# A change to a kernel

A Trainium2 kernel in raw Bass. Each change is traced through the code before it is run; then its result is given, and at the end why.

## The inputs

The reference program's inputs, by name, type and shape:

~~~text
x: float32 [32, 256, 128]
adj: float32 [32, 256, 256]
L0_gnn_w_se: float32 [3, 128]
L0_gnn_b_se: float32 [3]
L0_gnn_conv1_w: float32 [128, 128, 1]
L0_gnn_bn1_g: float32 [128]
L0_gnn_bn1_b: float32 [128]
L0_gnn_bn1_m: float32 [128]
L0_gnn_bn1_v: float32 [128]
L0_gnn_conv2_w: float32 [128, 128, 17]
L0_gnn_bn2_g: float32 [128]
L0_gnn_bn2_b: float32 [128]
L0_gnn_bn2_m: float32 [128]
L0_gnn_bn2_v: float32 [128]
L0_gnn_w_msg: float32 [128, 128]
L0_gnn_b_msg: float32 [128]
L0_gnn_w_ih: float32 [384, 256]
L0_gnn_b_ih: float32 [384]
L0_gnn_w_hh: float32 [384, 128]
L0_gnn_b_hh: float32 [384]
~~~

## The kernel

This version passes the check below. Parts that the changes do not touch are left out, as marked.

~~~python
import concourse.bass as bass
from concourse import mybir
from contextlib import ExitStack
P = 128
N_BATCH, N_NODE = 32, 256
STEP_B = 4
STEP_TOK = STEP_B * N_NODE
STEPS = N_BATCH // STEP_B
TILES = STEP_TOK // P
# ... lines 10 to 16 stand in the diff
NVEC = 14
def gnn_layer(nc, x_tok, x_chan, mask_t, vec_col, vec_row, msg_row, w1, w2, wg, wm, out):
    f32, f32r = mybir.dt.float32, mybir.dt.float32r
    ALU, ACT, AX = mybir.AluOpType, mybir.ActivationFunctionType, mybir.AxisListType
    ctx = ExitStack()
    with ctx:
        def sb(name, shape, dt=f32):
            return ctx.enter_context(nc.sbuf_tensor(name, shape, dt))
        def sem(name):
# ... lines 26 to 44 stand in the diff
        tmp_c = sb("tmp_c", [P, 2])
        minus_half = sb("minus_half", [P, P])
# ... lines 47 to 65 stand in the diff
        sq_el = sb("sq_el", [P, TILES, 3])
        sq, sq_a = sb("sq", [P, TILES, 1]), sb("sq_a", [P, TILES, 1])
        nsq_hi = sb("nsq_hi", [P, TILES, 1], f32r)
        se_parts = sb("se_parts", [P, TILES, 2, 3])
# ... lines 70 to 100 stand in the diff
        dve_set = sem("dve_set")
        w_ready = sem("w_ready")
# ... lines 103 to 115 stand in the diff
        PF, PM = 6, 5
        class Step:
            def __init__(self, j, c):
                self.j, self.c = j, c
            def __add__(self, d):
                return Step(self.j, self.c + d)
            def par(self):
                return self.c % 2
            def n(self):
                return self.j * 2 + self.c
            def after(self, per, k):
                return self.j * (2 * per) + (self.c * per + k)
            def load(self):
                return self.j * 16 + 16 * (self.c // 2 + 1)
# ... lines 130 to 134 left out
                body(Step(j, 1), True, True)
            body(Step((STEPS - 2) // 2, 0), True, False)
            body(Step((STEPS - 2) // 2, 1), False, False)
        def past(eng, semaphore, value):
            if not isinstance(value, int) or value > 0:
# ... lines 140 to 152 stand in the diff
            load_x(first)
# ... lines 154 to 179 stand in the diff
        @block.gpsimd
        def _(pool):
            chain = [0]
            def link(ins):
# ... lines 184 to 190 stand in the diff
            pool.memset(quarter[:], 0.25).then_inc(pool_set, 1)
            chain[0] = 5
            one3 = ones32[:, 0:3 * TILES].rearrange("p (t c) -> p t c", c=3)
            minus_one1, quarter1 = minus_one[:].unsqueeze(2), quarter[:].unsqueeze(2)
            link(pool.memset(ident[:], 0.0))
            link(pool.affine_select(out=ident[:], in_=ident[:], compare_op=ALU.not_equal, fill=1.0, base=0,
                                    pattern=[[-1, P]], channel_multiplier=1))
            link(pool.memset(feat[:], 0.0))
            link(pool.memset(feat[:, :, 12:14], 1.0))
            link(pool.memset(feat[:, :, 46:48], 1.0))
            def factors(s):
# ... lines 202 to 206 left out
                past(pool, ft_mm, s.after(2, 0))
                pool.wait_ge(se_act, s.after(3, 3))
                pool.tensor_tensor(se_hi[:], se[:], one3, ALU.mult)
                done(pool.tensor_tensor(sq_el[:], se[:], se[:], ALU.mult))
                pool.tensor_tensor(se_parts[:, :, 1, :], se[:], se_hi[:].bitcast(f32), ALU.subtract)
                pool.tensor_scalar(se_parts[:, :, 0, :], se_hi[:].bitcast(f32), 1.0, 0.0, ALU.mult, ALU.add)
                done(pool.tensor_tensor(sq_a[:], sq_el[:, :, 0:1], sq_el[:, :, 1:2], ALU.add))
# ... lines 214 to 216 left out
                for r in range(2):
                    pool.tensor_scalar(feat[:, :, 6 * r:6 * r + 6], pt, 1.0, 0.0, ALU.mult, ALU.add)
                    pool.tensor_scalar(feat[:, :, 32 + 6 * r:35 + 6 * r], se_parts[:, :, r, :], 2.0, 0.0, ALU.mult, ALU.add)
                    last = pool.tensor_scalar(feat[:, :, 35 + 6 * r:38 + 6 * r], se_parts[:, :, 1 - r, :], 2.0, 0.0, ALU.mult, ALU.add)
# ... lines 221 to 225 left out
                pool.tensor_scalar(feat[:, :, 45:46], sq_a[:], -1.0, 0.0, ALU.mult, ALU.add).then_inc(pf, 1)
            def moments(s):
# ... lines 228 to 234 left out
                pool.tensor_tensor(mo_sum[:], stats[:, :, 1:2], stats[:, :, 4:5], ALU.add)
                pool.tensor_tensor(mo_dif[:], stats[:, :, 1:2], stats[:, :, 4:5], ALU.subtract)
                done(pool.tensor_tensor(mo_dev[:], stats[:, :, 2:3], stats[:, :, 5:6], ALU.add))
                pool.tensor_tensor(mo_sq[:], mo_dif[:], mo_dif[:], ALU.mult)
                pool.tensor_scalar(mo_dev[:], mo_dev[:], 1.0 / P, EPS, ALU.mult, ALU.add)
                done(pool.tensor_scalar(mean[:], mo_sum[:], 0.5, 0.0, ALU.mult, ALU.add))
                done(pool.tensor_tensor(mo_sq[:], mo_sq[:], quarter1, ALU.mult))
                done(pool.tensor_tensor(mo_dev[:], mo_dev[:], mo_sq[:], ALU.add))
                pool.tensor_tensor(rstd[:], mo_dev[:], minus_half[:, 0:TILES].unsqueeze(2), ALU.pow).then_inc(pm, 1)
            moments(Step(0, 0))
            pool.wait_ge(s_vec, 16)
            pool.tensor_scalar(scale_c[:], vcol[:, V_V1:V_V2 + 1:4], 1.0, EPS, ALU.mult, ALU.add).then_inc(pool_pow, 1)
            pool.wait_ge(pool_pow, 1)
            pool.tensor_tensor(scale_c[:], scale_c[:], minus_half[:, 0:2], ALU.pow).then_inc(pool_pow, 1)
            pool.wait_ge(s_row, 32)
            pool.tensor_scalar(scale_r[:], vrow[:, 1, :], 1.0, EPS, ALU.mult, ALU.add).then_inc(pool_pow, 1)
            pool.wait_ge(pool_pow, 3)
            pool.tensor_tensor(scale_r[:], scale_r[:], minus_half[:], ALU.pow).then_inc(pool_pow, 1)
            factors(Step(0, 0))
            moments(Step(0, 1))
            def body(i, front, norm):
                if norm:
                    moments(i + 2)
# ... lines 258 to 269 stand in the diff
            def norm_evac(s):
                for k in range(2):
                    act.wait_ge(tr_done, s.after(2, k + 1))
                    act.activation(h[s.par()][:, halves(k)], bank[B_FRONT[k]][:], ACT.Relu).then_inc(h_done, 1)
                    act.activation(h_hi[s.par()][:, halves(k)], bank[B_FRONT[k]][:], ACT.Relu).then_inc(hh_done, 1)
            def conv1_evac(s):
# ... lines 276 to 283 stand in the diff
                    act.wait_ge(ms_mm, s.after(3, q + 1))
                    v = bank[B_MSG[q]][:, 0:nt * MSGW].rearrange("p (t c) -> p t c", c=MSGW)
                    if q == 0:
                        past(act, pf, s.after(PF, 0))
                    act.activation(se[:, t0:t0 + nt, :], v[:, :, P:P + 3], ACT.Copy).then_inc(se_act, 1)
                    act.activation(msg[:, t0:t0 + nt, :], v[:, :, 0:P], ACT.Relu).then_inc(ms_act, 1)
            def factor_evac(s):
                for k in range(2):
                    act.wait_ge(ft_mm, s.after(2, k + 1))
                    act.activation(f_nb[0:16, halves(k)], bank[B_FRONT[k]][0:16, :], ACT.Copy)
                    act.activation(f_nd[0:16, halves(k)], bank[B_FRONT[k]][32:48, :], ACT.Copy).then_inc(ft_act, 1)
            def exps(s):
                for b in range(STEP_B):
                    act.wait_ge(di_mm, s.after(STEP_B, b + 1))
                    act.activation(aff[:, b, :], bank[B_DIST[b]][:], ACT.Exp).then_inc(exp_done, 1)
            def agg_evac(s):
# ... lines 300 to 337 stand in the diff
                cand_tanh(i, 0)
                gate_tanh(i, 1)
                cand_tanh(i, 1)
                if front:
# ... lines 342 to 344 left out
        def _(dve):
            chain = [0]
            def link(ins):
                chain[0] += 1
                ins.then_inc(dve_set, 1)
                dve.wait_ge(dve_set, chain[0])
            def norm_stats(s):
                dve.wait_ge(s_x[s.par()], s.load())
                past(dve, pm, s.after(PM, 0))
                for t in range(TILES):
                    last = dve.bn_stats(stats[:, t, :], xt[s.par()][:, t, :])
# ... lines 356 to 364 stand in the diff
                for k in range(2):
# ... lines 366 to 385 stand in the diff
                    dve.tensor_tensor(agg_lo[:, halves(k)], bank[B_AGG[k]][:], agg_hi[:, halves(k)].bitcast(f32),
                                      ALU.subtract).then_inc(agl_done, 1)
            def conv2_split(i, k):
                dve.wait_ge(xc_done, i.after(2, k + 1))
                dve.tensor_copy(xc_hi[:, halves(k)], xc[:, halves(k)]).then_inc(xch_done, 1)
                dve.wait_ge(xch_done, i.after(2, k + 1))
                dve.tensor_tensor(xc_lo[:, halves(k)], xc[:, halves(k)], xc_hi[:, halves(k)].bitcast(f32),
# ... lines 393 to 410 stand in the diff
            dve.wait_ge(s_vec, 16)
            dve.wait_ge(pool_pow, 2)
            link(dve.tensor_tensor(scale_c[:], scale_c[:], vcol[:, V_G1:V_G2 + 1:4], ALU.mult))
            link(dve.tensor_tensor(tmp_c[:], scale_c[:], vcol[:, V_M1:V_M2 + 1:4], ALU.mult))
            link(dve.tensor_tensor(bias_c[:, 0:2], vcol[:, V_B1:V_B2 + 1:4], tmp_c[:], ALU.subtract))
            link(dve.tensor_tensor(bias_c[:, 2:4], vcol[:, V_IR:V_IZ + 1], vcol[:, V_HR:V_HZ + 1], ALU.add))
            dve.tensor_copy(bias_c[:, 4:5], vcol[:, V_IN:V_IN + 1])
            link(dve.tensor_scalar(bias_c[:, 2:4], bias_c[:, 2:4], 0.5, None, ALU.mult))
            dve.wait_ge(s_w1, 16)
            link(dve.tensor_copy(w1_hi[:], w1_raw[:]))
            dve.tensor_tensor(w1_lo[:], w1_raw[:], w1_hi[:].bitcast(f32), ALU.subtract).then_inc(w_ready, 1)
# ... lines 422 to 448 stand in the diff
            dve.tensor_copy(bias_ghn[0:1, :], ghn_hi[0:1, :].bitcast(f32))
            dve.tensor_tensor(bias_ghn[32:33, :], ghn_row[32:33, :], ghn_hi[32:33, :].bitcast(f32), ALU.subtract).then_inc(w_ready, 1)
# ... lines 451 to 471 stand in the diff
                update(i, 0)
                candidate(i, 1)
                update(i, 1)
                if front:
# ... lines 476 to 478 left out
        def _(pe):
            def mm(out_, w, x, start, stop):
                return pe.matmul(out_, w, x, start=start, stop=stop)
            def products(terms):
                return [(w, x) for (wh, wl), (xh, xl) in terms for w, x in ((wh, xh), (wh, xl), (wl, xh))]
            def group(out_, terms, extra=()):
                pairs = list(extra) + products(terms)
                for q, (w, x) in enumerate(pairs):
                    last = mm(out_, w, x, q == 0, q == len(pairs) - 1)
                return last
            def transpose_x(s):
# ... lines 490 to 496 stand in the diff
                pe.wait_ge(hl_done, s.after(2, 2))
                for k in range(2):
                    group(bank[B_FRONT[k]][:], [((w1_hi[:], w1_lo[:]), (h_hi[p][:, halves(k)], h_lo[p][:, halves(k)]))])\
                        .then_inc(c1_mm, 1)
            def messages(s):
                for q, (t0, nt) in enumerate(MSG_LOTS):
                    mm(bank[B_MSG[q]][:, 0:nt * MSGW], ones[:, 0:P], bias_msg[:, 0:nt * MSGW], True, False)
                    for t in range(nt):
                        last = mm(bank[B_MSG[q]][:, t * MSGW:(t + 1) * MSGW], h[s.par()][:, (t0 + t) * P:(t0 + t + 1) * P],
                                  wm_sb[:], False, t == nt - 1)
                    last.then_inc(ms_mm, 1)
            def transpose_factors(s):
                pe.wait_ge(pf, s.after(PF, PF))
                pe.wait_ge(c1_act, s.after(2, 2))
                for k in range(2):
                    for t in range(TILES // 2):
                        last = pe.transpose(bank[B_FRONT[k]][:, t * P:(t + 1) * P], feat[:, k * TILES // 2 + t, :], ident[:])
                    last.then_inc(ft_mm, 1)
            def distances(s):
                for b in range(STEP_B):
                    pe.wait_ge(ft_act, s.after(2, b // 2 + 1 if b else 2))
                    for m in range(MT):
                        at = b * N_NODE
                        last = mm(bank[B_DIST[b]][:, m * N_NODE:(m + 1) * N_NODE], f_nb[:, at + m * P:at + (m + 1) * P],
                                  f_nd[:, at:at + N_NODE], True, True)
                    last.then_inc(di_mm, 1)
            def aggregate(s):
                pe.wait_ge(exp_done, s.after(STEP_B, STEP_B))
                for b in range(STEP_B):
                    pe.wait_ge(aff_done, s.after(STEP_B, b + 1))
                    for m in range(MT):
                        last = mm(bank[B_AGG[b // 2]][:, (b % 2) * N_NODE:(b % 2 + 1) * N_NODE], msg[:, b * MT + m, :],
# ... lines 529 to 560 stand in the diff
            pe.wait_ge(w_ready, 1)
            conv1(z)
            pe.wait_ge(s_wm, 16)
            pe.wait_ge(w_ready, 2)
            messages(z)
# ... lines 566 to 598 stand in the diff
def kernel(**inputs):
    import numpy as np
    import concourse.bacc as bacc
    from concourse import mybir
    from concourse.bass_utils import run_bass_kernel_spmd
    a = {k.replace("L0_gnn_", ""): np.asarray(v) for k, v in inputs.items()}
    x, adj = a["x"], a["adj"]
    vectors = np.concatenate([np.stack([a[n] for n in _VECTORS]), a["b_ih"].reshape(3, P), a["b_hh"].reshape(3, P)])
    w_ih, w_hh = a["w_ih"], a["w_hh"]
    arrays = {
        "x_tok": x.reshape(STEPS, TILES, P, P).transpose(0, 2, 1, 3),
        "x_chan": x.reshape(STEPS, STEP_TOK, P).transpose(0, 2, 1),
# ... lines 611 to 617 stand in the diff
        "wm": np.concatenate([a["w_msg"].T, a["w_se"].T, np.zeros((P, 1), np.float32)], axis=1),
    }
    arrays = {k: np.ascontiguousarray(v) for k, v in arrays.items()}
    nc = bacc.Bacc("TRN2", target_bir_lowering=False, num_devices=1)
    args = [nc.dram_tensor(n, v.shape, mybir.dt.from_np(v.dtype), kind="ExternalInput").ap() for n, v in arrays.items()]
    out = nc.dram_tensor("out", (STEPS, P, STEP_TOK), mybir.dt.float32, kind="ExternalOutput").ap()
    gnn_layer(nc, *args, out)
    r = run_bass_kernel_spmd(nc, [arrays], core_ids=[0])
    return r.results[0]["out"].transpose(0, 2, 1).reshape(N_BATCH, N_NODE, P)
~~~

## The check

Each version is built for the chip and then run in the instruction-level simulator with its race detector on. The run must end, and the outputs must be finite and agree with the reference within bounds. A version can fail by a data race, a semaphore race, a deadlock, NaN or inf, wrong values, a read of memory that it has not written, or a refusal by the build. The simulator fills memory that was never written with NaN and refuses most reads of bytes that still belong to an earlier tile. The race detector takes semaphore waits and drains, with what follows from them, as order. Queue order serves between TensorE's matmuls and transposes, except in the row-tile case below; on another engine it does not order a compute instruction's write after an earlier compute instruction's read, whatever the distance. It also counts as data races, when nothing orders them, two engines on one PSUM bank and 32-partition quadrant, reads included; two matmuls from different row tiles of one tiling mode into one bank and quadrant; and two Pool instructions in which different Q7 cores both read or both write the same 16 partitions, the cores being counted from each operand's start partition. A wait on an engine's compute instruction covers its earlier compute instructions. Most reads of SBUF or PSUM bytes last written under another tensor's name are refused, padding included.

## Change 1, to the kernel above

~~~diff
--- before.py
+++ after.py
@@ -10,7 +10,11 @@
 HALF = 512
 MT = N_NODE // P
 TAPS, PAD = 17, 8
-ROW = N_NODE + 2 * PAD
+ROW = N_NODE + 2 * PAD + 4
+QN = N_NODE // 4
+QROW = QN + 4
+SROW = 2 * QROW + 2
+NW2 = TAPS + 20
 MSGW = P + 4
 EPS = 1e-5
 (V_G1, V_B1, V_M1, V_V1, V_G2, V_B2, V_M2, V_V2, V_IR, V_IZ, V_IN, V_HR, V_HZ, V_HN) = range(14)
@@ -26,19 +30,19 @@
             return ctx.enter_context(nc.semaphore(name))
         vcol = sb("vcol", [P, NVEC])
         vrow = sb("vrow", [P, 3, P])
-        mrow = sb("mrow", [P, 3 * MSGW])
+        mrow = sb("mrow", [P, MSGW])
         w1_raw = sb("w1_raw", [P, P])
-        w2_raw = sb("w2_raw", [P, TAPS, P])
-        wg_raw = sb("wg_raw", [P, 3, 3 * P])
+        back = sb("back", [P, 12 * HALF])
+        w2_raw = back[:, 0:NW2 * P].rearrange("p (t c) -> p t c", c=P)
+        wg_raw = back[:, NW2 * P:(NW2 + 9) * P].rearrange("p (s c) -> p s c", s=3)
         wm_sb = sb("wm_sb", [P, MSGW])
         w1_hi, w1_lo = sb("w1_hi", [P, P], f32r), sb("w1_lo", [P, P], f32r)
-        w2_hi, w2_lo = sb("w2_hi", [P, TAPS, P], f32r), sb("w2_lo", [P, TAPS, P], f32r)
+        w2_hi, w2_lo = sb("w2_hi", [P, NW2, P], f32r), sb("w2_lo", [P, NW2, P], f32r)
         wg_hi, wg_lo = sb("wg_hi", [P, 3, 3 * P], f32r), sb("wg_lo", [P, 3, 3 * P], f32r)
         ident = sb("ident", [P, P])
         ident_r = sb("ident_r", [P, P], f32r)
         ones = sb("ones", [P, HALF], f32r)
-        ones32 = sb("ones32", [P, HALF])
-        zeros32 = sb("zeros32", [P, 2 * HALF])
+        ones32 = sb("ones32", [P, 3 * TILES])
         scale_r = sb("scale_r", [P, P])
         scale_c = sb("scale_c", [P, 2])
         bias_c = sb("bias_c", [P, 5])
@@ -47,19 +51,20 @@
         minus_one, quarter = sb("minus_one", [P, TILES]), sb("quarter", [P, TILES])
         ghn_row = sb("ghn_row", [P, P])
         ghn_hi = sb("ghn_hi", [P, P], f32r)
-        mrow_hi = sb("mrow_hi", [P, 3 * MSGW], f32r)
+        mrow_hi = sb("mrow_hi", [P, MSGW], f32r)
         bias_ghn = sb("bias_ghn", [P, P], f32r)
         bias_msg = sb("bias_msg", [P, 3 * MSGW], f32r)
         xt = [sb(f"xt{k}", [P, TILES, P]) for k in range(2)]
         stats = sb("stats", [P, TILES, 6])
         mo_sum, mo_dif, mo_dev, mo_sq, mean, rstd = (sb(n, [P, TILES, 1]) for n in ("mo_sum", "mo_dif", "mo_dev", "mo_sq", "mean", "rstd"))
-        xn = sb("xn", [P, TILES, P])
         h = [sb(f"h{k}", [P, STEP_TOK]) for k in range(2)]
         h_hi = [sb(f"h_hi{k}", [P, STEP_TOK], f32r) for k in range(2)]
         h_lo = [sb(f"h_lo{k}", [P, STEP_TOK], f32r) for k in range(2)]
-        c1 = sb("c1", [P, STEP_B, N_NODE])
-        c1_hi = [sb(f"c1_hi{k}", [P, STEP_B, ROW], f32r) for k in range(2)]
-        c1_lo = [sb(f"c1_lo{k}", [P, STEP_B, ROW], f32r) for k in range(2)]
+        c1 = sb("c1", [P, STEP_B, ROW])
+        half_dif = sb("half_dif", [P, 2, STEP_B, SROW])
+        quart_dif = sb("quart_dif", [P, 3, 2, STEP_B, QROW])
+        quart_hi = sb("quart_hi", [P, 3, 3, STEP_B, QROW], f32r)
+        quart_lo = sb("quart_lo", [P, 3, 3, STEP_B, QROW], f32r)
         msg = sb("msg", [P, TILES, P])
         se = sb("se", [P, TILES, 3])
         se_hi = sb("se_hi", [P, TILES, 3], f32r)
@@ -70,31 +75,30 @@
         feat = sb("feat", [P, TILES, P])
         f_nb = sb("f_nb", [P, STEP_TOK], f32r)
         f_nd = sb("f_nd", [P, STEP_TOK], f32r)
-        mask = [sb(f"mask{k}", [P, STEP_B, HALF]) for k in range(2)]
+        mask = sb("mask", [P, STEP_B, HALF])
         aff = sb("aff", [P, STEP_B, HALF])
         agg_hi, agg_lo = sb("agg_hi", [P, STEP_TOK], f32r), sb("agg_lo", [P, STEP_TOK], f32r)
-        xc = sb("xc", [P, STEP_TOK])
+        xc = back[:, 0:STEP_TOK]
+        tr, tz, cand, dif = ([back[:, (2 + 2 * q + k) * HALF:(3 + 2 * q + k) * HALF] for k in range(2)] for q in range(4))
+        rg = pre = tr
+        zd = upd = dif
+        p_sum, q_sum = back[:, 10 * HALF:11 * HALF], back[:, 11 * HALF:12 * HALF]
+        pp = sb("pp", [P, HALF // 2])
         xc_hi, xc_lo = sb("xc_hi", [P, STEP_TOK], f32r), sb("xc_lo", [P, STEP_TOK], f32r)
         res = [sb(f"res{k}", [P, STEP_TOK]) for k in range(2)]
-        tr = [sb(f"tr{k}", [P, HALF]) for k in range(2)]
-        tz = [sb(f"tz{k}", [P, HALF]) for k in range(2)]
-        rg = pre = tr
-        cand = [sb(f"cand{k}", [P, HALF]) for k in range(2)]
-        dif = [sb(f"dif{k}", [P, HALF]) for k in range(2)]
-        zd = upd = dif
-        y = [sb(f"y{k}", [P, HALF]) for k in range(2)]
         bank = [ctx.enter_context(nc.psum_tensor(f"bank{k}", [P, HALF], f32)) for k in range(8)]
-        B_AGG = (0, 4)
-        B_C2 = (1, 0)
+        B_PR = (0, 3, 0)
+        B_PP = 1
         B_FRONT = (2, 3)
         B_MSG = (4, 5, 6)
         B_R, B_Z, B_GN, B_IN = 4, 5, 6, 7
-        B_DIST = (2, 3, 1, 0)
+        B_DIST = (2, 3, 0, 1)
+        B_AGG = (4, 5)
         MSG_LOTS = [(0, 3), (3, 3), (6, 2)]
         s_vec, s_row, s_w1, s_w2, s_wg, s_wm = (sem(n) for n in ("s_vec", "s_row", "s_w1", "s_w2", "s_wg", "s_wm"))
         s_x = [sem(f"s_x{k}") for k in range(2)]
         s_res = [sem(f"s_res{k}") for k in range(2)]
-        s_mask = [sem(f"s_mask{k}") for k in range(2)]
+        s_mask = sem("s_mask")
         s_out = [sem(f"s_out{k}") for k in range(2)]
         pool_set = sem("pool_set")
         pool_pow = sem("pool_pow")
@@ -103,13 +107,16 @@
         st_done, pm, xn_done = sem("st_done"), sem("pm"), sem("xn_done")
         tr_done = sem("tr_done")
         h_done, hh_done, hl_done = sem("h_done"), sem("hh_done"), sem("hl_done")
-        c1_mm, c1_act, c1h_done, c1l_done = sem("c1_mm"), sem("c1_act"), sem("c1h_done"), sem("c1l_done")
+        c1_mm, c1_act = sem("c1_mm"), sem("c1_act")
+        hd_done, qd_done, qh_done, ql_done = sem("hd_done"), sem("qd_done"), sem("qh_done"), sem("ql_done")
         ms_mm, ms_act, se_act = sem("ms_mm"), sem("ms_act"), sem("se_act")
         pf = sem("pf")
         ft_mm, ft_act = sem("ft_mm"), sem("ft_act")
         di_mm, exp_done, aff_done = sem("di_mm"), sem("exp_done"), sem("aff_done")
         ag_mm, agh_done, agl_done = sem("ag_mm"), sem("agh_done"), sem("agl_done")
-        c2_mm, xc_done, xch_done, xcl_done = sem("c2_mm"), sem("xc_done"), sem("xch_done"), sem("xcl_done")
+        c2_mm = sem("c2_mm")
+        pp_act, ps_done, qs_done, yc_done = sem("pp_act"), sem("ps_done"), sem("qs_done"), sem("yc_done")
+        xs_done, xc_done, xch_done, xcl_done = sem("xs_done"), sem("xc_done"), sem("xch_done"), sem("xcl_done")
         g_mm = sem("g_mm")
         tr_act, tz_act, rg_done, pre_done, cand_done = (sem(n) for n in ("tr_act", "tz_act", "rg_done", "pre_done", "cand_done"))
         dif_done, zd_done, upd_done, y_done = sem("dif_done"), sem("zd_done"), sem("upd_done"), sem("y_done")
@@ -140,13 +147,25 @@
                 eng.wait_ge(semaphore, value)
         def halves(k):
             return slice(k * HALF, (k + 1) * HALF)
+        def half_seq(c):
+            return (c1[:], 1, 2) if c == 0 else (half_dif[:, c - 1], 0, 1)
+        def evens(x, first, step, n):
+            return bass.AP(x.tensor, x.offset + first, [x.ap[0], [2 * step, 2], x.ap[-2], [2 * step, n]])
+        def odds(x, first, step, n):
+            return bass.AP(x.tensor, x.offset + first + step, [x.ap[0], x.ap[-2], [2 * step, n]])
+        def twice(x):
+            return x.unsqueeze(1).to_broadcast([P, 2] + list(x.shape[1:]))
+        def flat(x):
+            return x.rearrange("p a b v -> p (a b v)")
+        def two(x):
+            return x.rearrange("p (f n) -> p f n", f=2)
         block = ctx.enter_context(nc.Block())
         @block.sync
         def _(sp):
             def load_x(s):
                 sp.dma_start(xt[s.par()][:], x_tok[bass.ds(s.n(), 1)].rearrange("o p t c -> p (o t) c")).then_inc(s_x[s.par()], 16)
             def load_mask(s):
-                sp.dma_start(mask[s.par()][:], mask_t[bass.ds(s.n(), 1)].rearrange("o p b n -> p (o b) n")).then_inc(s_mask[s.par()], 16)
+                sp.dma_start(mask[:], mask_t[bass.ds(s.n(), 1)].rearrange("o p b n -> p (o b) n")).then_inc(s_mask, 16)
             def load_res(s):
                 sp.dma_start(res[s.par()][:], x_chan[bass.ds(s.n(), 1)].rearrange("o p t -> p (o t)")).then_inc(s_res[s.par()], 16)
             first = Step(0, 0)
@@ -154,26 +173,29 @@
             sp.dma_start(vcol[:], vec_col).then_inc(s_vec, 16)
             sp.dma_start(vrow[:].rearrange("p v c -> p (v c)"), vec_row.to_broadcast([P, 3 * P])).then_inc(s_row, 16)
             sp.dma_start(w1_raw[:], w1).then_inc(s_w1, 16)
-            sp.dma_start(mrow[:], msg_row.to_broadcast([P, 3 * MSGW])).then_inc(s_row, 16)
+            sp.dma_start(mrow[:], msg_row.to_broadcast([P, MSGW])).then_inc(s_row, 16)
             sp.dma_start(wm_sb[:], wm).then_inc(s_wm, 16)
             load_mask(first)
             load_x(first + 1)
-            sp.dma_start(w2_raw[:], w2).then_inc(s_w2, 16)
-            sp.dma_start(wg_raw[:], wg).then_inc(s_wg, 16)
+            sp.dma_start(w2_raw[:, 0:TAPS], w2).then_inc(s_w2, 16)
+            sp.dma_start(wg_raw, wg).then_inc(s_wg, 16)
             load_res(first)
+            sp.wait_ge(aff_done, first.after(STEP_B, STEP_B))
             load_mask(first + 1)
             def body(i, front, norm):
                 if front:
-                    past(sp, y_done, i.after(2, 0))
+                    for k in range(2):
+                        past(sp, s_out[k], i.after(16, 0))
                     load_res(i + 1)
                 if norm:
-                    sp.wait_ge(xn_done, i.after(1, 1))
+                    sp.wait_ge(tr_done, i.after(2, 2))
                     load_x(i + 2)
-                    sp.wait_ge(aff_done, i.after(STEP_B, STEP_B))
+                for k in range(2):
+                    sp.wait_ge(y_done, i.after(2, k + 1))
+                    sp.dma_start(out[bass.ds(i.n(), 1), :, halves(k)].rearrange("o p t -> p (o t)"), res[i.par()][:, halves(k)]).then_inc(s_out[k], 16)
+                if norm:
+                    sp.wait_ge(aff_done, (i + 1).after(STEP_B, STEP_B))
                     load_mask(i + 2)
-                for k in range(2):
-                    sp.wait_ge(y_done, i.after(2, k + 1))
-                    sp.dma_start(out[bass.ds(i.n(), 1), :, halves(k)].rearrange("o p t -> p (o t)"), y[k][:]).then_inc(s_out[k], 16)
             steps(sp, body)
             for k in range(2):
                 sp.wait_ge(s_out[k], 16 * STEPS)
@@ -184,7 +206,10 @@
                 chain[0] += 1
                 ins.then_inc(pool_set, 1)
                 pool.wait_ge(pool_set, chain[0])
-            pool.memset(zeros32[:], 0.0).then_inc(pool_set, 1)
+            for m in (f_nb, f_nd, bias_msg, bias_ghn):
+                pool.memset(m[:].bitcast(f32), 0.0)
+            pool.memset(ones[:].bitcast(f32), 1.0)
+            pool.memset(c1[:], 0.0).then_inc(pool_set, 1)
             pool.memset(ones32[:], 1.0).then_inc(pool_set, 1)
             pool.memset(minus_half[:], -0.5).then_inc(pool_set, 1)
             pool.memset(minus_one[:], -1.0).then_inc(pool_set, 1)
@@ -258,12 +283,14 @@
                 if front:
                     factors(i + 1)
                 for k in range(2):
+                    pool.wait_ge(yc_done, i.after(2, 2))
+                    pool.tensor_tensor(xc[:, halves(k)], xc[:, halves(k)], h[i.par()][:, halves(k)], ALU.add).then_inc(xs_done, 1)
+                for k in range(2):
                     pool.wait_ge(cand_done, i.after(2, k + 1))
-                    pool.tensor_tensor(dif[k][:], h[i.par()][:, halves(k)], cand[k][:], ALU.subtract).then_inc(dif_done, 1)
+                    pool.tensor_tensor(dif[k], h[i.par()][:, halves(k)], cand[k], ALU.subtract).then_inc(dif_done, 1)
                     pool.wait_ge(upd_done, i.after(2, k + 1))
                     pool.wait_ge(s_res[i.par()], i.load())
-                    past(pool, s_out[k], i.after(16, 0))
-                    pool.tensor_tensor(y[k][:], upd[k][:], res[i.par()][:, halves(k)], ALU.add).then_inc(y_done, 1)
+                    pool.tensor_tensor(res[i.par()][:, halves(k)], upd[k], res[i.par()][:, halves(k)], ALU.add).then_inc(y_done, 1)
             steps(pool, body)
         @block.scalar
         def _(act):
@@ -276,8 +303,9 @@
                 for k in range(2):
                     act.wait_ge(c1_mm, s.after(2, k + 1))
                     if k == 0:
-                        past(act, c1l_done, s.after(2, 0))
-                    act.activation(c1[:, 2 * k:2 * k + 2, :], bank[B_FRONT[k]][:].rearrange("p (b n) -> p b n", b=2),
+                        past(act, ql_done, s.after(3, 0))
+                        past(act, qh_done, s.after(3, 0))
+                    act.activation(c1[:, 2 * k:2 * k + 2, PAD:PAD + N_NODE], bank[B_FRONT[k]][:].rearrange("p (b n) -> p b n", b=2),
                                    ACT.Relu, bias=bias_c[:, 0:1], scale=scale_c[:, 0:1]).then_inc(c1_act, 1)
             def msg_evac(s):
                 for q, (t0, nt) in enumerate(MSG_LOTS):
@@ -300,38 +328,54 @@
                 for k in range(2):
                     act.wait_ge(ag_mm, s.after(2, k + 1))
                     act.activation(agg_hi[:, halves(k)], bank[B_AGG[k]][:], ACT.Copy).then_inc(agh_done, 1)
-            def conv2_evac(i, k):
-                act.wait_ge(c2_mm, i.after(2, k + 1))
-                past(act, xcl_done, i.after(2, 0))
-                act.activation(xc[:, halves(k)], bank[B_C2[k]][:], ACT.Relu, bias=bias_c[:, 1:2]).then_inc(xc_done, 1)
+            def quarter_hi(s, c):
+                act.wait_ge(qd_done, s.after(3, c + 1))
+                past(act, c2_mm, s.after(6, 2 * c - 4))
+                act.activation(quart_hi[:, c, 0], odds(*half_seq(c), QROW), ACT.Copy)
+                act.activation(flat(quart_hi[:, c, 1:3]), flat(quart_dif[:, c]),
+                               ACT.Copy).then_inc(qh_done, 1)
+            def pp_evac(i):
+                act.wait_ge(c2_mm, i.after(6, 2))
+                past(act, ps_done, i.after(1, 0))
+                act.activation(pp[:], bank[B_PP][:, 0:HALF // 2], ACT.Copy).then_inc(pp_act, 1)
+            def conv2_relu(i, k):
+                act.wait_ge(xs_done, i.after(2, k + 1))
+                act.activation(xc[:, halves(k)], xc[:, halves(k)], ACT.Relu, bias=bias_c[:, 1:2]).then_inc(xc_done, 1)
             def gate_tanh(i, k):
-                act.wait_ge(g_mm, i.after(8, 4 * k + 1))
-                act.activation(tr[k][:], bank[B_R][:], ACT.Tanh, bias=bias_c[:, 2:3], scale=0.5).then_inc(tr_act, 1)
-                act.wait_ge(g_mm, i.after(8, 4 * k + 2))
-                act.activation(tz[k][:], bank[B_Z][:], ACT.Tanh, bias=bias_c[:, 3:4], scale=0.5).then_inc(tz_act, 1)
+                act.wait_ge(g_mm, i.after(6, 3 * k + 1))
+                act.activation(tr[k], bank[B_R][:], ACT.Tanh, bias=bias_c[:, 2:3], scale=0.5).then_inc(tr_act, 1)
+                act.wait_ge(g_mm, i.after(6, 3 * k + 2))
+                act.activation(tz[k], bank[B_Z][:], ACT.Tanh, bias=bias_c[:, 3:4], scale=0.5).then_inc(tz_act, 1)
             def cand_tanh(i, k):
                 act.wait_ge(pre_done, i.after(2, k + 1))
                 past(act, upd_done, i.after(2, 0))
-                act.activation(cand[k][:], pre[k][:], ACT.Tanh, bias=bias_c[:, 4:5]).then_inc(cand_done, 1)
+                act.activation(cand[k], pre[k], ACT.Tanh, bias=bias_c[:, 4:5]).then_inc(cand_done, 1)
             act.wait_ge(dve_set, 5)
             z = Step(0, 0)
             norm_evac(z)
             conv1_evac(z)
             msg_evac(z)
-            act.wait_ge(w_ready, 4)
+            act.wait_ge(pool_set, 10)
             factor_evac(z)
             exps(z)
             agg_evac(z)
+            for c in range(3):
+                quarter_hi(z, c)
             def body(i, front, norm):
                 if front:
                     past(act, dif_done, i.after(2, 0))
                     norm_evac(i + 1)
-                conv2_evac(i, 0)
+                pp_evac(i)
                 if front:
                     conv1_evac(i + 1)
                     msg_evac(i + 1)
+                    quarter_hi(i + 1, 0)
+                    quarter_hi(i + 1, 1)
                     factor_evac(i + 1)
-                conv2_evac(i, 1)
+                conv2_relu(i, 0)
+                conv2_relu(i, 1)
+                if front:
+                    quarter_hi(i + 1, 2)
                 gate_tanh(i, 0)
                 if front:
                     exps(i + 1)
@@ -356,9 +400,8 @@
                 last.then_inc(st_done, 1)
             def norm_apply(s):
                 dve.wait_ge(pm, s.after(PM, PM))
-                past(dve, tr_done, s.after(2, 0))
                 for t in range(TILES):
-                    last = dve.tensor_scalar(xn[:, t, :], xt[s.par()][:, t, :], mean[:, t, :], rstd[:, t, :],
+                    last = dve.tensor_scalar(xt[s.par()][:, t, :], xt[s.par()][:, t, :], mean[:, t, :], rstd[:, t, :],
                                              ALU.subtract, ALU.mult)
                 last.then_inc(xn_done, 1)
             def norm_split(s):
@@ -366,20 +409,42 @@
                     dve.wait_ge(hh_done, s.after(2, k + 1))
                     dve.tensor_tensor(h_lo[s.par()][:, halves(k)], h[s.par()][:, halves(k)],
                                       h_hi[s.par()][:, halves(k)].bitcast(f32), ALU.subtract).then_inc(hl_done, 1)
-            def conv1_split(s):
-                for k in range(2):
-                    b = slice(2 * k, 2 * k + 2)
-                    dve.wait_ge(c1_act, s.after(2, k + 1))
-                    hi = c1_hi[s.par()][:, b, PAD:PAD + N_NODE]
-                    dve.tensor_copy(hi, c1[:, b, :]).then_inc(c1h_done, 1)
-                    dve.wait_ge(c1h_done, s.after(2, k + 1))
-                    dve.tensor_tensor(c1_lo[s.par()][:, b, PAD:PAD + N_NODE], c1[:, b, :], hi.bitcast(f32),
-                                      ALU.subtract).then_inc(c1l_done, 1)
+            def differences(s):
+                dve.wait_ge(c1_act, s.after(2, 2))
+                past(dve, qh_done, s.after(3, 0))
+                dve.tensor_tensor(half_dif[:, :, :, 0:SROW - 1], evens(c1[:], 0, 1, SROW - 1), twice(odds(c1[:], 0, 1, SROW - 1)), ALU.subtract).then_inc(hd_done, 1)
+                dve.wait_ge(hd_done, s.after(1, 1))
+                for c in range(3):
+                    dve.tensor_tensor(quart_dif[:, c], evens(*half_seq(c), QROW), twice(odds(*half_seq(c), QROW)),
+                                      ALU.subtract).then_inc(qd_done, 1)
+            def quarter_lo(s, c):
+                dve.wait_ge(qh_done, s.after(3, c + 1))
+                dve.tensor_tensor(quart_lo[:, c, 0], odds(*half_seq(c), QROW), quart_hi[:, c, 0].bitcast(f32), ALU.subtract)
+                dve.tensor_tensor(flat(quart_lo[:, c, 1:3]), flat(quart_dif[:, c]), flat(quart_hi[:, c, 1:3]).bitcast(f32),
+                                  ALU.subtract).then_inc(ql_done, 1)
+            def own_p(c):
+                at = (c % 2) * (HALF // 2)
+                return twice(bank[B_PP][:, at:at + HALF // 2])
+            def p_combine(i):
+                dve.wait_ge(pp_act, i.after(1, 1))
+                past(dve, qs_done, i.after(2, 0))
+                dve.tensor_tensor(two(p_sum), twice(pp[:]), two(bank[B_PR[0]][:]),
+                                  ALU.add).then_inc(ps_done, 1)
+            def combine(i, c):
+                dve.wait_ge(c2_mm, i.after(6, 2 * c + 2))
+                dve.wait_ge(ps_done, i.after(1, 1))
+                past(dve, yc_done, i.after(2, c - 1))
+                dve.tensor_tensor(two(q_sum), two(p_sum), own_p(c), ALU.add).then_inc(qs_done, 1)
+                dve.wait_ge(qs_done, i.after(2, c))
+                past(dve, xcl_done, i.after(2, 0))
+                out_ = xc.rearrange("p (b v f) -> p f b v", b=STEP_B, f=4)[:, c - 1:4:2]
+                dve.tensor_tensor(out_, q_sum.rearrange("p (f b v) -> p f b v", f=2, b=STEP_B),
+                                  bank[B_PR[c]][:].rearrange("p (f b v) -> p f b v", f=2, b=STEP_B), ALU.add).then_inc(yc_done, 1)
             def masks(s):
-                dve.wait_ge(s_mask[s.par()], s.load())
+                dve.wait_ge(s_mask, s.after(16, 16))
                 for b in range(STEP_B):
                     dve.wait_ge(exp_done, s.after(STEP_B, b + 1))
-                    dve.tensor_tensor(aff[:, b, :], aff[:, b, :], mask[s.par()][:, b, :], ALU.mult).then_inc(aff_done, 1)
+                    dve.tensor_tensor(aff[:, b, :], aff[:, b, :], mask[:, b, :], ALU.mult).then_inc(aff_done, 1)
             def agg_split(s):
                 for k in range(2):
                     dve.wait_ge(agh_done, s.after(2, k + 1))
@@ -393,18 +458,17 @@
                                   ALU.subtract).then_inc(xcl_done, 1)
             def candidate(i, k):
                 dve.wait_ge(tr_act, i.after(2, k + 1))
-                dve.wait_ge(g_mm, i.after(8, 4 * k + 3))
-                dve.scalar_tensor_tensor(rg[k][:], tr[k][:], 1.0, bank[B_GN][:], ALU.add, ALU.mult).then_inc(rg_done, 1)
+                dve.scalar_tensor_tensor(rg[k], tr[k], 1.0, bank[B_GN][:], ALU.add, ALU.mult).then_inc(rg_done, 1)
                 dve.wait_ge(rg_done, i.after(2, k + 1))
-                dve.wait_ge(g_mm, i.after(8, 4 * k + 4))
-                dve.tensor_tensor(pre[k][:], rg[k][:], bank[B_IN][:], ALU.add).then_inc(pre_done, 1)
+                dve.wait_ge(g_mm, i.after(6, 3 * k + 3))
+                dve.tensor_tensor(pre[k], rg[k], bank[B_IN][:], ALU.add).then_inc(pre_done, 1)
             def update(i, k):
                 dve.wait_ge(dif_done, i.after(2, k + 1))
                 dve.wait_ge(tz_act, i.after(2, k + 1))
-                dve.scalar_tensor_tensor(zd[k][:], tz[k][:], 1.0, dif[k][:], ALU.add, ALU.mult).then_inc(zd_done, 1)
+                dve.scalar_tensor_tensor(zd[k], tz[k], 1.0, dif[k], ALU.add, ALU.mult).then_inc(zd_done, 1)
                 dve.wait_ge(zd_done, i.after(2, k + 1))
                 past(dve, y_done, i.after(2, 0))
-                dve.scalar_tensor_tensor(upd[k][:], zd[k][:], 0.5, cand[k][:], ALU.mult, ALU.add).then_inc(upd_done, 1)
+                dve.scalar_tensor_tensor(upd[k], zd[k], 0.5, cand[k], ALU.mult, ALU.add).then_inc(upd_done, 1)
             z = Step(0, 0)
             norm_stats(z)
             norm_apply(z)
@@ -422,27 +486,20 @@
             norm_split(z)
             dve.wait_ge(s_row, 32)
             dve.wait_ge(pool_set, 10)
-            dve.tensor_copy(ones[:], ones32[:])
-            dve.tensor_copy(bias_msg[:], zeros32[:, 0:3 * MSGW])
-            dve.tensor_copy(f_nb[:], zeros32[:])
-            dve.tensor_copy(f_nd[:], zeros32[:])
             link(dve.tensor_copy(mrow_hi[:], mrow[:]))
-            dve.tensor_copy(bias_msg[0:1, :], mrow_hi[0:1, :].bitcast(f32))
-            dve.tensor_tensor(bias_msg[32:33, :], mrow[32:33, :], mrow_hi[32:33, :].bitcast(f32), ALU.subtract).then_inc(w_ready, 1)
-            conv1_split(z)
-            for k in range(2):
-                for c in (c1_hi, c1_lo):
-                    for edge in (0, PAD + N_NODE):
-                        last = dve.tensor_copy(c[k][:, :, edge:edge + PAD], zeros32[:, 0:STEP_B * PAD].rearrange("p (b e) -> p b e", b=STEP_B))
-            last.then_inc(w_ready, 2)
+            for t in range(3):
+                at = slice(t * MSGW, (t + 1) * MSGW)
+                dve.tensor_copy(bias_msg[0:1, at], mrow_hi[0:1, :].bitcast(f32))
+                last = dve.tensor_tensor(bias_msg[32:33, at], mrow[32:33, :], mrow_hi[32:33, :].bitcast(f32), ALU.subtract)
+            last.then_inc(w_ready, 1)
+            differences(z)
             masks(z)
             norm_stats(z + 1)
             norm_apply(z + 1)
             dve.wait_ge(s_wg, 16)
             link(dve.tensor_scalar(wg_raw[:, 0, 2 * P:3 * P], wg_raw[:, 0, 2 * P:3 * P], 0.5, None, ALU.mult))
-            link(dve.tensor_copy(wg_hi[:], wg_raw[:]))
-            dve.tensor_tensor(wg_lo[:], wg_raw[:], wg_hi[:].bitcast(f32), ALU.subtract)
-            dve.tensor_copy(bias_ghn[:], zeros32[:, 0:P])
+            link(dve.tensor_copy(wg_hi[:], wg_raw))
+            dve.tensor_tensor(wg_lo[:], wg_raw, wg_hi[:].bitcast(f32), ALU.subtract)
             dve.tensor_copy(ident_r[:], ident[:])
             link(dve.tensor_scalar(ghn_row[:], vrow[:, 2, :], 0.5, None, ALU.mult))
             link(dve.tensor_copy(ghn_hi[:], ghn_row[:]))
@@ -451,21 +508,42 @@
             dve.wait_ge(pool_pow, 4)
             link(dve.tensor_tensor(scale_r[:], scale_r[:], vrow[:, 0, :], ALU.mult))
             dve.wait_ge(s_w2, 16)
-            link(dve.tensor_tensor(w2_raw[:], w2_raw[:], scale_r[:].unsqueeze(1).to_broadcast([P, TAPS, P]), ALU.mult))
-            link(dve.tensor_copy(w2_hi[:], w2_raw[:]))
-            dve.tensor_tensor(w2_lo[:], w2_raw[:], w2_hi[:].bitcast(f32), ALU.subtract).then_inc(w_ready, 1)
+            taps = w2_raw[:, 0:TAPS]
+            link(dve.tensor_tensor(taps, taps, scale_r[:].unsqueeze(1).to_broadcast([P, TAPS, P]), ALU.mult))
+            def tap(b):
+                return w2_raw[:, b:b + 13:4]
+            def sums(k):
+                return w2_raw[:, TAPS + 4 * k:TAPS + 4 * k + 4]
+            dve.tensor_tensor(sums(1), tap(0), tap(1), ALU.add)
+            dve.tensor_tensor(sums(3), tap(0), tap(2), ALU.add)
+            dve.tensor_tensor(sums(4), tap(1), tap(3), ALU.add)
+            link(dve.tensor_tensor(sums(2), tap(2), tap(3), ALU.add))
+            link(dve.tensor_tensor(sums(0), sums(1), sums(2), ALU.add))
+            link(dve.tensor_copy(w2_hi[:], w2_raw))
+            dve.tensor_tensor(w2_lo[:], w2_raw, w2_hi[:].bitcast(f32), ALU.subtract).then_inc(w_ready, 1)
+            for c in range(3):
+                quarter_lo(z, c)
             agg_split(z)
             def body(i, front, norm_on):
                 if front:
                     norm_split(i + 1)
                 if norm_on:
                     norm_stats(i + 2)
-                conv2_split(i, 0)
-                if front:
-                    conv1_split(i + 1)
+                p_combine(i)
+                if front:
+                    differences(i + 1)
                 if norm_on:
                     norm_apply(i + 2)
+                combine(i, 1)
+                if front:
+                    quarter_lo(i + 1, 0)
+                combine(i, 2)
+                if front:
+                    quarter_lo(i + 1, 1)
+                conv2_split(i, 0)
                 conv2_split(i, 1)
+                if front:
+                    quarter_lo(i + 1, 2)
                 candidate(i, 0)
                 if front:
                     masks(i + 1)
@@ -490,7 +568,7 @@
                 pe.wait_ge(xn_done, s.after(1, 1))
                 for k in range(2):
                     for t in range(TILES // 2):
-                        last = pe.transpose(bank[B_FRONT[k]][:, t * P:(t + 1) * P], xn[:, k * TILES // 2 + t, :], ident[:])
+                        last = pe.transpose(bank[B_FRONT[k]][:, t * P:(t + 1) * P], xt[s.par()][:, k * TILES // 2 + t, :], ident[:])
                     last.then_inc(tr_done, 1)
             def conv1(s):
                 p = s.par()
@@ -529,32 +607,74 @@
                                   aff[:, b, m * N_NODE:(m + 1) * N_NODE], m == 0, m == MT - 1)
                     if b % 2:
                         last.then_inc(ag_mm, 1)
-            def conv2(i, k):
-                p = i.par()
-                c = slice(2 * k, 2 * k + 2)
-                o = bank[B_C2[k]][:].rearrange("p (b n) -> p b n", b=2)
-                keep = [(ident_r[:], x[p][:, halves(k)].rearrange("p (b n) -> p b n", b=2)) for x in (h_hi, h_lo)]
-                group(o, [((w2_hi[:, t, :], w2_lo[:, t, :]), (c1_hi[p][:, c, t:t + N_NODE], c1_lo[p][:, c, t:t + N_NODE]))
-                          for t in range(TAPS)], keep).then_inc(c2_mm, 1)
-            def gates(i, k):
+            def weights(c, d, t):
+                at = {(0, 0): TAPS, (0, 1): TAPS + 4, (0, 2): TAPS + 8, (1, 0): TAPS + 12, (2, 0): TAPS + 16}.get((c, d))
+                if t == 4:
+                    at = TAPS - 1
+                elif at is None:
+                    at = 4 * t + (c - 1) + 2 * (d - 1)
+                else:
+                    at += t
+                return w2_hi[:, at, :], w2_lo[:, at, :]
+            def wide(c, d):
+                if d:
+                    o = bank[B_PR[c]][:, (d - 1) * HALF // 2:d * HALF // 2]
+                else:
+                    o = bank[B_PP][:, (c % 2) * HALF // 2:(c % 2 + 1) * HALF // 2]
+                taps = range(5 if c < 2 and d < 2 else 4)
+                return group(o.rearrange("p (b v) -> p b v", b=STEP_B),
+                             [(weights(c, d, t), (quart_hi[:, c, d, :, t:t + QN], quart_lo[:, c, d, :, t:t + QN])) for t in taps])
+            def conv2_p(i):
+                pe.wait_ge(ql_done, i.after(3, 3))
+                pe.wait_ge(exp_done, i.after(STEP_B, STEP_B))
+                wide(0, 1)
+                wide(0, 2).then_inc(c2_mm, 1)
+                wide(0, 0).then_inc(c2_mm, 1)
+            def conv2_q(i):
+                wide(1, 1)
+                wide(1, 2).then_inc(c2_mm, 1)
+                pe.wait_ge(pp_act, i.after(1, 1))
+                wide(1, 0).then_inc(c2_mm, 1)
+            def conv2_r(i):
+                pe.wait_ge(ps_done, i.after(1, 1))
+                wide(2, 1)
+                wide(2, 2).then_inc(c2_mm, 1)
+                pe.wait_ge(qs_done, i.after(2, 1))
+                wide(2, 0).then_inc(c2_mm, 1)
+            def part(b, terms, first, last_):
+                pairs = products(terms)
+                for q, (w, x) in enumerate(pairs):
+                    last = mm(bank[b][:], w, x, first and q == 0, last_ and q == len(pairs) - 1)
+                return last
+            def gates(i, k, front):
                 p = i.par()
                 hid = (h_hi[p][:, halves(k)], h_lo[p][:, halves(k)])
                 con = (xc_hi[:, halves(k)], xc_lo[:, halves(k)])
                 agg = (agg_hi[:, halves(k)], agg_lo[:, halves(k)])
                 def w(src, gate):
                     return wg_hi[:, src, gate * P:(gate + 1) * P], wg_lo[:, src, gate * P:(gate + 1) * P]
-                group(bank[B_R][:], [(w(0, 0), hid), (w(2, 0), agg), (w(1, 0), con)]).then_inc(g_mm, 1)
                 if k:
-                    pe.wait_ge(tz_act, i.after(2, k))
-                group(bank[B_Z][:], [(w(0, 1), hid), (w(2, 1), agg), (w(1, 1), con)]).then_inc(g_mm, 1)
+                    pe.wait_ge(tr_act, i.after(2, 1))
+                part(B_R, [(w(0, 0), hid), (w(2, 0), agg)], True, False)
                 if k:
-                    pe.wait_ge(rg_done, i.after(2, k))
-                group(bank[B_GN][:], [(w(0, 2), hid)], [(bias_ghn[:], ones[:])]).then_inc(g_mm, 1)
+                    pe.wait_ge(tz_act, i.after(2, 1))
+                part(B_Z, [(w(0, 1), hid), (w(2, 1), agg)], True, False)
                 if k:
-                    pe.wait_ge(pre_done, i.after(2, k))
+                    pe.wait_ge(rg_done, i.after(2, 1))
+                mm(bank[B_GN][:], bias_ghn[:], ones[:], True, False)
+                part(B_GN, [(w(0, 2), hid)], False, True)
+                if k:
+                    pe.wait_ge(pre_done, i.after(2, 1))
                 else:
                     past(pe, pre_done, i.after(2, 0))
-                group(bank[B_IN][:], [(w(2, 2), agg), (w(1, 2), con)]).then_inc(g_mm, 1)
+                part(B_IN, [(w(2, 2), agg)], True, False)
+                if k == 0 and front:
+                    pe.wait_ge(yc_done, i.after(2, 2))
+                    distances(i + 1)
+                pe.wait_ge(xcl_done, i.after(2, k + 1))
+                part(B_R, [(w(1, 0), con)], False, True).then_inc(g_mm, 1)
+                part(B_Z, [(w(1, 1), con)], False, True).then_inc(g_mm, 1)
+                part(B_IN, [(w(1, 2), con)], False, True).then_inc(g_mm, 1)
             z = Step(0, 0)
             pe.wait_ge(pool_set, 10)
             transpose_x(z)
@@ -566,33 +686,29 @@
             transpose_factors(z)
             distances(z)
             aggregate(z)
-            pe.wait_ge(w_ready, 6)
+            pe.wait_ge(w_ready, 4)
             def body(i, front, norm):
                 if front:
                     transpose_x(i + 1)
-                pe.wait_ge(c1l_done, i.after(2, 2))
-                pe.wait_ge(exp_done, i.after(STEP_B, STEP_B))
-                conv2(i, 0)
+                conv2_p(i)
                 if front:
                     conv1(i + 1)
                     past(pe, pre_done, i.after(2, 0))
-                    pe.wait_ge(agl_done, i.after(2, 2))
+                pe.wait_ge(agl_done, i.after(2, 2))
+                if front:
                     messages(i + 1)
-                else:
-                    pe.wait_ge(agl_done, i.after(2, 2))
-                conv2(i, 1)
+                    pe.wait_ge(c1_act, (i + 1).after(2, 2))
+                conv2_q(i)
+                conv2_r(i)
+                pe.wait_ge(yc_done, i.after(2, 1))
                 if front:
                     transpose_factors(i + 1)
                     pe.wait_ge(ms_act, (i + 1).after(3, 3))
-                pe.wait_ge(xcl_done, i.after(2, 1))
-                gates(i, 0)
-                pe.wait_ge(xcl_done, i.after(2, 2))
-                if front:
-                    distances(i + 1)
-                pe.wait_ge(tr_act, i.after(2, 1))
-                gates(i, 1)
+                gates(i, 0, front)
+                gates(i, 1, front)
                 if front:
                     pe.wait_ge(tr_act, i.after(2, 2))
+                    pe.wait_ge(tz_act, i.after(2, 2))
                     aggregate(i + 1)
             steps(pe, body)
 _VECTORS = ["bn1_g", "bn1_b", "bn1_m", "bn1_v", "bn2_g", "bn2_b", "bn2_m", "bn2_v"]
@@ -611,7 +727,7 @@
         "mask_t": adj.transpose(0, 2, 1).reshape(STEPS, STEP_B, MT, P, N_NODE).transpose(0, 3, 1, 2, 4).reshape(STEPS, P, STEP_B, HALF),
         "vec_col": vectors.T,
         "vec_row": np.concatenate([a["bn2_g"], a["bn2_v"], a["b_hh"][2 * P:]]).reshape(1, 3 * P),
-        "msg_row": np.tile(np.concatenate([a["b_msg"], a["b_se"], np.zeros(1, np.float32)]), 3).reshape(1, 3 * MSGW),
+        "msg_row": np.concatenate([a["b_msg"], a["b_se"], np.zeros(1, np.float32)]).reshape(1, MSGW),
         "w1": a["conv1_w"][:, :, 0].T,
         "w2": a["conv2_w"].transpose(1, 2, 0),
         "wg": np.stack([w_hh.T, w_ih[:, :P].T, w_ih[:, P:].T], axis=1),
~~~

### Trace

1. Hunks in order.
- Constants: ROW 276, QN 64, QROW 68, SROW 138, NW2 37.
- Buffers: `back` takes in w2_raw, wg_raw, xc, tr/tz/cand/dif, p_sum and q_sum; half_dif, quart_* and pp are new; xn, y, zeros32 and the second mask go.
- Banks: B_PR (0,3,0), B_PP 1, B_AGG (4,5), B_DIST (2,3,0,1).
- Semaphores: hd/qd/qh/ql, pp_act, ps/qs/yc, xs; s_mask is single.
- AP helpers are added. SP loads are reordered and stores come from res.
- Pool memsets f32r buffers and adds h to xc. ACT gains quarter_hi, pp_evac and conv2_relu.
- DVE gains differences, quarter_lo and combines, and normalises xt in place.
- PE runs a nine-part convolution, and gates are split with g_mm at 6 per step. msg_row shrinks.

2. Space, in 4-byte words. vcol to w1_raw 658, back 6144, wm 132, w1 256, w2 9472, wg 2304, identities 256, ones 512 and 24, scales and constants about 281. ghn/mrow_hi/bias 912, xt 2048, stats and moments 96, h trio 6144. c1 1104, half_dif 1104, quart_dif 1632, quart_hi/lo 4896, msg 1024, se group 144, feat 1024, f_nb/f_nd 2048. mask, aff, agg, xc pair and res at 2048 each, pp 256. The total is about 52711 words, or 210844 bytes. The Trainium skill's SBUF page gives 224 − 16 KiB, about 212992 bytes. Some 2.1 KB remain for rounding of small tensors, so it fits, narrowly.

3. Do views in `back` overlap badly? w2_raw spans 0:4736, wg_raw 4736:5888; xc is 0:1024, the gate views 1024:5120, p_sum 5120:5632, q_sum 5632:6144. Weight views are last read by `dve.tensor_tensor(w2_lo[:], ...).then_inc(w_ready, 1)`. PE waits `w_ready, 4` before conv2_p; the count is w1 1, bias_msg 2, bias_ghn 3, w2 4. The first p_combine and combine wait on pp_act or c2_mm, which descend from that. One tensor name owns all these bytes.

4. Bounds of the views. `evens(c1[:], 0, 1, 137)` tops at 2+272=274 of 276. `half_seq(0)` evens top at 1+4+268=273, odds at 3+268=271. On half_dif, evens top at 2+134=136 and odds at 135; column 137 is unwritten and unread. c1 padding comes from `pool.memset(c1[:], 0.0)`, and ACT writes only 8:264. Matmul slices t:t+64 with t ≤ 4 end at 68.

5. Is the arithmetic the 17-tap convolution? With E, O the even and odd samples, y_even = (W0+W1)*O + W0*(E−O), and y_odd = (W0+W1)*O + W1*(E shifted−O). half_dif f=0 and f=1 match. The second level repeats it. For c=1: d=1 uses 4t and tap 16, d=2 uses 4t+2, d=0 uses sums(3)=tap0+tap2 plus tap 16. For c=2: 4t+1, 4t+3, sums(4). For c=0: sums(1), sums(2), sums(0), with tap 16 where `5 if c < 2 and d < 2`. The output index 4v+2f+(c−1) is `[:, c - 1:4:2]`. The lost identity term returns as Pool's `xc + h` before the biased ReLU. Values agree; each DVE instruction has one PSUM input.

6. PSUM banks 0, 1, 3. conv2_p writes 0 and 1 after exp_done. pp_evac reads bank 1; `pe.wait_ge(pp_act, ...)` precedes wide(1,0) there. wide(2,1) enters bank 0 after ps_done, wide(2,0) enters bank 1 after `qs_done, i.after(2, 1)`. wide(1,1) enters bank 3 after the next step's c1_act 2; in the last body after exp_done. combine(1) frees bank 3 by yc_done 1, before transpose_factors; distances wait for yc_done 2. A second start in a bank clears bits, not data, as the PSUM page says, and the first half is already complete.

7. Banks 4 to 7. aggregate waits tr_act 2 and tz_act 2; messages and gates wait agl_done 2. For bank 6 without front, does anything order the previous rg read? agl_done for step i comes from agg_split, after candidate(i−1,1) on DVE, so that wait covers it. candidate lost its wait for GN; GN matmuls precede the B_R `con` group, whose g_mm 3k+1 leads to tr_act, and matmuls complete in order.

8. Reuse of quarter buffers. For step i+1, `past(act, c2_mm, s.after(6, 2 * c - 4))` is 6i+2, 6i+4, 6i+6 for c=0,1,2, exactly when PE ends that part. At step 0 the values are −4, −2, 0 and are skipped. quarter_lo waits qh_done, inheriting this. differences waits c1_act, which follows conv1_evac's ql_done and qh_done waits, so old half_dif and quart_dif readers are done, DVE's own included. hd_done orders write to read; qh_done carries qd_done back.

9. Same-engine reuse on DVE and Pool. q_sum: past yc_done 2i, then 2i+1. p_sum: past qs_done 2i. xc: past xcl_done 2i. In-place xt follows bn_stats through st_done and pm. Pool's dif(i) over upd read by y(i−1): cand_done descends from xs_done(i), a later Pool instruction than y(i−1), so the chain orders them.

10. DMA buffers. load_x(i+2) waits tr_done of step i, the last reader. load_res(i+1) waits both s_out at 16n, so res of i−1 is stored. The single mask: load for step 1 after aff_done 4, for i+2 after aff_done of i+1; masks wait `s.after(16, 16)` = 16n+16, one load in flight. The last two stores may overlap on s_out, but only the wait for 16·8 follows.

11. Deadlock, middle trip. PE: conv2_p(i), conv1, messages, c1_act, conv2_q, conv2_r, yc 1, transpose_factors, gates. DVE: p_combine, differences, norm_apply, combine 1, lo 0, combine 2, lo 1, splits, lo 2. ACT passes pp, conv1, messages, hi 0, hi 1, factors before conv2_relu. conv2_relu needs Pool after factors(i+1) and yc 2; PE needs yc 1 for factor transposes; hi 0 and hi 1 need c2_mm 2 and 4, already issued. Distances need ft_act and precede g_mm 1, so exps follow gate_tanh 0. gates(i,1) needs tr, tz, rg, pre of half 0, all reachable. SP's load_x(i+2) precedes its y_done wait, so norm_stats is served. Last bodies drop the i+1 items in pairs. No cycle.

12. Setup. f_nb, f_nd, ones, bias_msg and bias_ghn are zeroed or set on Pool; ACT, PE and DVE wait `pool_set, 10` before use (1 to 5, then five links). `m[:].bitcast(f32)` on f32r buffers writes 0.0 and 1.0, exact in any rounding; whether the builder minds a float32 producer for an f32r matmul operand, the Trainium skill does not say.

13. Weighing: no fault on any traced schedule. The riskiest access is wide(2,0) reusing the first half of bank 1 beside DVE's reads, closed by `pe.wait_ge(qs_done, i.after(2, 1))`. Residual doubt is the f32r memset and the tight space. The forecast is a pass.

Verdict before the run: it passes the check (chance of passing: 77 in 100).

### Result

The version passed the check.

## Why change 1 passed

A near version failed with a data race:

~~~text
RaceCondition: Single-core race (core 0)
READ(mask) without proper synchronization with prior op WRITE(mask) that updates s_mask to 128, but this READ only waited on s_mask >= 112. The prior op is SDMA packets on HWDGE queue of SP (qSPDynamicHW) engines 0,1,2,3,4,5,6,7,8,9,10,11,12,13,14,15 (#41 on engine 0).
Prior Instruction I-171 :  SP DMACopy out=[dt.float32@mask_set:[[2048, 128], [1, 2048]], R64[SP_bcreg0_lo:SP_bcreg0_hi]] in=[dt.float32@mask_t_set:R[SP_tmp_169][[2048, 128], [1, 2048]], R64[SP_bcreg0_lo:SP_bcreg0_hi]] queue=qSPDynamicHW mode=Copy oob_is_err=True cce_op=AluOpType.bypass single_packet=False ant_dge_precooked=True  update:S[s_mask]+=16
[cut]
~~~

From that version to this one:

~~~diff
--- before.py
+++ after.py
@@ -442,5 +442,5 @@
                                   bank[B_PR[c]][:].rearrange("p (f b v) -> p f b v", f=2, b=STEP_B), ALU.add).then_inc(yc_done, 1)
             def masks(s):
-                dve.wait_ge(s_mask, s.load())
+                dve.wait_ge(s_mask, s.after(16, 16))
                 for b in range(STEP_B):
                     dve.wait_ge(exp_done, s.after(STEP_B, b + 1))
~~~

The single mask buffer is where this could most easily have broken. Each load is `sp.dma_start(mask[:], ...).then_inc(s_mask, 16)`, so step n's data is complete only at 16n + 16. The line that keeps it right is `dve.wait_ge(s_mask, s.after(16, 16))`: 16 at step 0, 32 at step 1, 128 at step 7.

The near version kept `s.load()`, which is `self.j * 16 + 16 * (self.c // 2 + 1)`. That counted loads per parity, right for the old pair `s_mask[s.par()]`. On one semaphore it asks 16 at step 1 and 64 at step 7. The message shows the result: the read of `mask` is not ordered after the write that brings `s_mask` to 128. It prints a wait of 112, which the printed formula does not give. The message as printed, cut at its end, does not name the read; DVE's multiply in `masks` is the only printed line that reads `mask`.

The rule comes from the message and from the DMA page: only the full increment says the data has landed. The opposite direction, load over an earlier read, is held for step 1 by `sp.wait_ge(aff_done, first.after(STEP_B, STEP_B))` and from step 2 on by `sp.wait_ge(aff_done, (i + 1).after(STEP_B, STEP_B))`; together with the mask wait, this leaves one mask load in flight.

The trace in hindsight. The forecast was right. Step 10 decided it: it counted `s.after(16, 16)` as 16n+16 against one load in flight, which the near version's race confirms. The space total recounts to 52711 words, 210844 bytes. Step 13 ranked `wide(2,0)` as riskiest; the only tested break is the mask wait. Step 7 placed `agg_split` after `candidate(i−1,1)` in the loop, step 9 used the `st_done` wait in `moments`, and step 11 followed `factors`; each leans partly on left-out lines. The pass settles, for the build and simulator, the doubts over tight space and the f32r memset; a chip is not run.

To carry over. When a double buffer with one semaphore per parity becomes a single buffer with one semaphore, recompute every wait value for the new count per step, at step 1 and at the last step.
